# A change to a kernel

A Trainium2 kernel in raw Bass. Each change is traced through the code before it is run; then its result is given, and at the end why.

## The inputs

From the reference program:

~~~python
kernel_name = 'mk_vit_tower_d1_tok_img768_r4_f0a727'
~~~

The reference program's inputs, by name, type and shape:

~~~text
x: float32 [64, 3, 224, 224]
L0_tok_W_lin: float32 [192, 768]
L0_tok_b_lin: float32 [192]
L0_tok_cls_token: float32 [1, 192]
L0_attn_qkv_weight: float32 [576, 192]
L0_attn_proj_weight: float32 [192, 192]
L0_ffn_gate_weight: float32 [8, 192]
L0_ffn_gate_bias: float32 [8]
L0_ffn_w1: float32 [8, 128, 192]
L0_ffn_w2: float32 [8, 192, 128]
L0_ffn_w3: float32 [8, 128, 192]
L0_ffn_sw1: float32 [128, 192]
L0_ffn_sw2: float32 [192, 128]
L0_ffn_sw3: float32 [128, 192]
~~~

## The kernel

This version passes the check below. Parts that the changes do not touch are left out, as marked.

~~~python
from contextlib import ExitStack
import concourse.bass as bass
from concourse import mybir
F32 = mybir.dt.float32
F16 = mybir.dt.float16
ACT = mybir.ActivationFunctionType
ALU = mybir.AluOpType
AX = mybir.AxisListType
IMAGES = 64
CHANNELS, SIDE, GRID = 3, 224, 14
PS = SIDE // GRID
PATCHES = GRID * GRID
TOKENS = PATCHES + 1
PCHUNKS = CHANNELS * PS * PS // 128
TR = 99
SLOTS = 2 * TR
KEYS = (TR - 1, TR)
C = 192
KC = C // 2
HEADS, D = 12, 16
PAIRS = HEADS // 2
QUAD = 4
QUADS = HEADS // QUAD
QB = 32
VB = 32
EXPERTS, INTER = 8, 128
NE = EXPERTS + 1
EGROUPS = 4
TOTAL = IMAGES * TOKENS
LANES = 4
GT = 128 * LANES
FULL = TOTAL // GT
REST = (TOTAL - FULL * GT) // LANES
SX = 64.0
SW = 256.0
SS = SX * SW
SV = 16.0
SQ = 16.0
SA = 64.0
EPS = 1e-5
UNROLL = 8
HB = 8
def reached(value):
    return not isinstance(value, int) or value > 0
def settle(eng, settled):
    eng.sem_inc(settled, 1)
class Index:
    def __init__(self, i, c, unroll=UNROLL, limit=IMAGES):
        self.i, self.c, self.unroll, self.limit = i, c, unroll, limit
    def back(self, d):
        return Index(self.i, self.c - d, self.unroll, self.limit)
    @property
    def known(self):
        return isinstance(self.i, int)
    def active(self):
        return not self.known or 0 <= self.unroll * self.i + self.c < self.limit
    def times(self, per, plus=0):
        return self.i * (self.unroll * per) + (self.c * per + plus)
    def halves(self, per, plus=0):
        return self.i * (self.unroll // 2 * per) + (self.c // 2 * per + plus)
    def quarters(self, per, plus=0):
        return self.i * (self.unroll // 4 * per) + (self.c // 4 * per + plus)
    def mod(self, m):
        return self.c % m
def vit_layer(nc, xp, w_lin, bias_cls, w_qkv, w_proj, w_gate, gate_bias, w13, w2,
              ident, before4, before8, out):
    hidden_dram = nc.dram_tensor("hidden_dram", [IMAGES, TOKENS, C], F32).ap()
    with ExitStack() as ctx:
        def sb(name, shape, dt=F32):
            return ctx.enter_context(nc.sbuf_tensor(name, shape, dt))
        def sem(name):
            return ctx.enter_context(nc.semaphore(name))
        with ExitStack():
            def stage(name, shape):
                return sb(name, shape)
            def split_pair(name, shape):
                return sb(name + "_hi", shape, F16), sb(name + "_lo", shape, F16)
            qkv_hi, qkv_lo = split_pair("qkv", [KC, 2, 3 * C])
            proj_hi, proj_lo = split_pair("proj", [KC, 2, C])
            gate_hi, gate_lo = split_pair("gate", [KC, 2, EXPERTS])
            w13_hi, w13_lo = split_pair("w13", [KC, 2, NE, 2, INTER])
            w2_hi, w2_lo = split_pair("w2", [INTER, NE, C])
            id32 = sb("id32", [128, 128])
            biascls = sb("biascls", [TR, 2, C])
            gbias = sb("gbias", [128, LANES, EXPERTS])
            bef4 = sb("bef4", [128, EGROUPS, EGROUPS])
            bef8 = sb("bef8", [128, EXPERTS, EXPERTS])
            eps = sb("eps", [128, 1])
            minus_half = sb("minus_half", [128, LANES])
            eps_qk = sb("eps_qk", [128, 1])
            lin_f = stage("lin_f", [128, PCHUNKS, C])
            qkv_f = stage("qkv_f", [KC, 2, 3 * C])
            proj_f = stage("proj_f", [KC, 2, C])
            gate_f = stage("gate_f", [KC, 2, EXPERTS])
            w13_f = stage("w13_f", [KC, 2, NE, 2, INTER])
            w2_f = stage("w2_f", [INTER, NE, C])
            qk_mean = stage("qk_mean", [KC, 2, 2 * HEADS])
            weights = [(qkv_f, qkv_hi, qkv_lo, w_qkv),
                       (proj_f, proj_hi, proj_lo, w_proj), (gate_f, gate_hi, gate_lo, w_gate),
                       (w13_f, w13_hi, w13_lo, w13), (w2_f, w2_hi, w2_lo, w2)]
            others = [(lin_f, w_lin), (id32, ident), (biascls, bias_cls), (gbias, gate_bias), (bef4, before4), (bef8, before8)]
            xin = [sb(f"xin{p}", [128, PCHUNKS, SLOTS]) for p in range(4)]
            h = [sb(f"h{p}", [TR, 2, C]) for p in range(HB)]
            stats = sb("stats", [TR, 2, 6])
            meanvar = sb("meanvar", [TR, 2, 2])
            h_rstd = sb("h_rstd", [TR, 2])
            h_lnvar = sb("h_lnvar", [TR, 2])
            xnorm = sb("xnorm", [TR, 2, C])
            xT_hi = sb("xT_hi", [KC, 2, SLOTS], F16)
            xT_lo = sb("xT_lo", [KC, 2, SLOTS], F16)
            qk_sq = sb("qk_sq", [TR, 2 * HEADS, D])
            qk_var = sb("qk_var", [TR, 2 * HEADS])
            qk_lnvar = sb("qk_lnvar", [TR, 2 * HEADS])
            qk_rstd = sb("qk_rstd", [TR, 2 * HEADS])
            qk_norm = [sb(f"qk_norm{t}", [TR, 2 * HEADS, QB]) for t in range(2)]
            qT = [sb(f"qT{p}", [128, QUADS, SLOTS]) for p in range(2)]
            kT = [sb(f"kT{p}", [128, QUADS, SLOTS]) for p in range(2)]
            v = [sb(f"v{p}", [TR, 2, HEADS, VB]) for p in range(2)]
            prob = [sb(f"prob{q}", [TR, QUAD, 2, SLOTS]) for q in range(QUADS)]
            oT = [sb(f"oT{p}", [128, QUADS, SLOTS]) for p in range(2)]
            o_rden = sb("o_rden", [TR, 2, HEADS])
            o_norm = sb("o_norm", [TR, 2, C])
            onT_hi = sb("onT_hi", [KC, 2, SLOTS], F16)
            onT_lo = sb("onT_lo", [KC, 2, SLOTS], F16)
            h2 = [sb(f"h2{p}", [TR, 2, C]) for p in range(2)]
            w_loaded = [sem(f"w_loaded{n}") for n in range(len(weights))]
            consts_loaded = sem("consts_loaded")
            w_centred = sem("w_centred")
            w_hi_done = sem("w_hi_done")
            w_lo_done = sem("w_lo_done")
            consts_set = sem("consts_set")
            v_zeroed = sem("v_zeroed")
            with nc.Block() as block:
                @block.sync
                def _(sp):
                    for n, (f, _, _, dram) in enumerate(weights):
                        sp.dma_start(f[:], dram).then_inc(w_loaded[n], 16)
                    for tile, dram in others:
                        sp.dma_start(tile[:], dram).then_inc(consts_loaded, 16)
                    sp.wait_ge(consts_loaded, 16 * len(others))
                @block.scalar
                def _(act):
                    for n, (f, hi, _, _) in enumerate(weights):
                        act.wait_ge(w_loaded[n], 16)
                        if n == 0:
                            act.wait_ge(w_centred, 3)
                        act.activation(hi[:], f[:], ACT.Copy, scale=SW).then_inc(w_hi_done, 1)
                @block.vector
                def _(dve):
                    dve.wait_ge(w_loaded[0], 16)
                    for k in range(2):
                        qk = qkv_f[:, k, 0:2 * C].rearrange("p (h d) -> p h d", d=D)
                        dve.tensor_reduce(qk_mean[:, k, :], qk, AX.X, ALU.add).then_inc(w_centred, 1)
                    dve.wait_ge(w_centred, 2)
                    dve.tensor_scalar(qk_mean[:], qk_mean[:], 1.0 / D, None, ALU.mult).then_inc(w_lo_done, 1)
                    dve.wait_ge(w_lo_done, 1)
                    for k in range(2):
                        qk = qkv_f[:, k, 0:2 * C].rearrange("p (h d) -> p h d", d=D)
                        mean = qk_mean[:, k, :].unsqueeze(2).broadcast_to([KC, 2 * HEADS, D])
                        last = dve.tensor_tensor(qk, qk, mean, ALU.subtract)
                    last.then_inc(w_centred, 1)
                    for n, (f, hi, lo, _) in enumerate(weights):
                        dve.wait_ge(w_hi_done, n + 1)
                        dve.scalar_tensor_tensor(out=lo[:], in0=f[:], scalar=SW, in1=hi[:],
                                                 op0=ALU.mult, op1=ALU.subtract).then_inc(w_lo_done, 1)
                @block.gpsimd
                def _(pool):
                    pool.memset(eps[:], EPS)
                    pool.memset(minus_half[:], -0.5)
                    pool.memset(eps_qk[:], (SS / SQ) ** 2 * EPS)
                    for t in range(2):
                        pool.memset(qk_norm[t][:], 0.0)
                    for p in range(2):
                        pool.memset(v[p][:], 0.0).then_inc(v_zeroed, 1)
                    pool.wait_ge(v_zeroed, 2)
                    for p in range(2):
                        last = pool.memset(v[p][:].rearrange("p t h e -> p (t h) e")[:, :, D:D + 1], 1.0)
                    last.then_inc(consts_set, 1)
                    pool.wait_ge(consts_set, 1)
        phase_a(nc, xp, hidden_dram, sem, locals())
        phase_b(nc, hidden_dram, out, sem, sb, locals())
def phase_a(nc, xp, hidden_dram, sem, bufs):
    (lin_f, qkv_hi, qkv_lo, proj_hi, proj_lo, id32, biascls, eps, eps_qk, xin,
     h, stats, meanvar, h_rstd, h_lnvar, xnorm, xT_hi, xT_lo, qk_sq, qk_var, qk_lnvar, qk_rstd,
     qk_norm, qT, kT, v, prob, oT, o_rden, o_norm, onT_hi, onT_lo, h2) = (
        bufs[n] for n in (
            "lin_f qkv_hi qkv_lo proj_hi proj_lo id32 biascls eps eps_qk xin "
            "h stats meanvar h_rstd h_lnvar xnorm xT_hi xT_lo qk_sq qk_var qk_lnvar qk_rstd "
            "qk_norm qT kT v prob oT o_rden o_norm onT_hi onT_lo h2").split())
    with ExitStack() as ctx:
        def ps(name, shape, dt=F32):
            return ctx.enter_context(nc.psum_tensor(name, shape, dt))
        ps_hid = ps("ps_hid", [128, 512])
        ps_qk = ps("ps_qk", [128, 512])
        ps_mix = ps("ps_mix", [128, 512])
        ps_o = ps("ps_o", [128, 512])
        ps_sc = ps("ps_sc", [128, QUAD, 512])
        hid = ps_hid[0:TR, 0:2 * C].rearrange("p (t c) -> p t c", t=2)
        x_feat = ps_qk[0:KC, 0:2 * SLOTS].rearrange("p (k s) -> p k s", k=2)
        qk_ps = ps_qk[0:TR, 0:2 * C].rearrange("p (h d) -> p h d", d=D)
        qkT_ps = ps_mix[:, 0:QUADS * TR].rearrange("p (b s) -> p b s", s=TR)
        o_feat = ps_mix[0:KC, 0:2 * SLOTS].rearrange("p (k s) -> p k s", k=2)
        o_tok = ps_mix[0:TR, 0:QUADS * 128].rearrange("p (h e) -> p h e", e=VB)
        tok = ps_mix[0:TR, 0:2 * C].rearrange("p (t c) -> p t c", t=2)
        sc = ps_sc[0:TR, :, 0:2 * SLOTS].rearrange("p h (m s) -> p h m s", m=2)
        o_quad = ps_o[:, 0:SLOTS]
        x_in = [sem(f"x_in{p}") for p in range(4)]
        h2_out = [sem(f"h2_out{p}") for p in range(2)]
        hid_done, xT_done, qk_done, v_done = sem("hid_done"), sem("xT_done"), sem("qk_done"), sem("v_done")
        qkT_done, sc_done, av_done = sem("qkT_done"), sem("sc_done"), sem("av_done")
        otok_done, onT_done, proj_done = sem("otok_done"), sem("onT_done"), sem("proj_done")
        xThi_done, sq_done, exp_done = sem("xThi_done"), sem("sq_done"), sem("exp_done")
        qkT_out, v_set, oT_out, onThi_done = sem("qkT_out"), sem("v_set"), sem("oT_out"), sem("onThi_done")
        h_done, stats_done, mv_done = sem("h_done"), sem("stats_done"), sem("mv_done")
        xnorm_done, xTlo_done, qkvar_done, qknorm_done = (
            sem("xnorm_done"), sem("xTlo_done"), sem("qkvar_done"), sem("qknorm_done"))
        rden_done, onorm_done, onTlo_done, h2_done = (
            sem("rden_done"), sem("onorm_done"), sem("onTlo_done"), sem("h2_done"))
        hln_done, hrstd_done, qkln_done, qkrstd_done = (
            sem("hln_done"), sem("hrstd_done"), sem("qkln_done"), sem("qkrstd_done"))
        def run(fori, step):
            first = 1
            for k in range(first * UNROLL):
                step(Index(0, k))
            with fori(first, IMAGES // UNROLL) as i:
                for c in range(UNROLL):
                    step(Index(i, c))
            for k in range(IMAGES, IMAGES + 5):
                step(Index(0, k))
        block = ctx.enter_context(nc.Block())
        @block.sync
        def _(sp):
            def load(n):
                q = n.mod(4)
                if reached(n.times(1, -3)):
                    sp.wait_ge(hid_done, n.times(1, -3))
                sp.dma_start(xin[q][:], xp[n.times(1)]).then_inc(x_in[q], 16)
            def store(n):
                p = n.mod(2)
                sp.wait_ge(h2_done, n.times(1, 1))
                image = hidden_dram[n.times(1)]
                sp.dma_start(image[1:TOKENS].rearrange("(t p) c -> p t c", t=2),
                             h2[p][0:TR - 1, :, :]).then_inc(h2_out[p], 16)
                sp.dma_start(image[0:1], h2[p][TR - 1:TR, 1, :]).then_inc(h2_out[p], 16)
            def step(k):
                if k.active():
                    load(k)
                if k.back(5).active():
                    store(k.back(5))
            run(sp.Fori, step)
            for p in range(2):
                sp.wait_ge(h2_out[p], 32 * (IMAGES // 2))
        @block.tensor
        def _(pe):
            def products(outs, lhs, rhs, chunks):
                (lhs_hi, lhs_lo), (rhs_hi, rhs_lo) = lhs, rhs
                for k in range(chunks):
                    pe.matmul(outs, lhs_hi(k), rhs_hi(k), start=(k == 0), stop=False)
                    pe.matmul(outs, lhs_hi(k), rhs_lo(k), start=False, stop=False)
                    last = pe.matmul(outs, lhs_lo(k), rhs_hi(k), start=False, stop=(k == chunks - 1))
                return last
            def embed(n, part):
                q = n.mod(4)
                if part == 0:
                    pe.wait_ge(x_in[q], n.quarters(16, 16))
                    if reached(n.times(1)):
                        pe.wait_ge(h_done, n.times(1))
                    if reached(n.times(1, -1)):
                        pe.wait_ge(v_set, n.times(1, -1))
                for j in range(4 * part, 4 * part + 4):
                    t, k = j // PCHUNKS, j % PCHUNKS
                    last = pe.matmul(hid[:, t, :], xin[q][:, k, t * TR:(t + 1) * TR], lin_f[:, k, :],
                                     start=(k == 0), stop=(k == PCHUNKS - 1))
                if part == 2:
                    last.then_inc(hid_done, 1)
            def transpose_tokens(feat, src, done):
                for t in range(2):
                    for k in range(2):
                        last = pe.transpose(feat[:, k, t * TR:(t + 1) * TR], src[:, t, k * KC:(k + 1) * KC],
                                            id32[0:TR, 0:TR])
                last.then_inc(done, 1)
            def from_xT(outs, t, cols):
                s = slice(t * TR, (t + 1) * TR)
                return products(outs, (lambda k: xT_hi[:, k, s], lambda k: xT_lo[:, k, s]),
                                (lambda k: qkv_hi[:, k, cols], lambda k: qkv_lo[:, k, cols]), 2)
            def qk(n, t):
                if t == 0:
                    pe.wait_ge(xThi_done, n.times(1, 1))
                    pe.wait_ge(xTlo_done, n.times(1, 1))
                if reached(n.times(2, t)):
                    pe.wait_ge(qknorm_done, n.times(2, t))
                from_xT(ps_qk[0:TR, 0:2 * C], t, slice(0, 2 * C)).then_inc(qk_done, 1)
            def values(n, embedded):
                if embedded.active():
                    pe.wait_ge(h_done, embedded.times(1, 1))
                for t in range(2):
                    last = from_xT(hid[:, t, :], t, slice(2 * C, 3 * C))
                last.then_inc(v_done, 1)
            def transpose_qk(n, t, w):
                if w == 0:
                    pe.wait_ge(qknorm_done, n.times(2, t + 1))
                if reached(n.times(4, 2 * t + w)):
                    pe.wait_ge(qkT_out, n.times(4, 2 * t + w))
                part = qk_norm[t][:, w * HEADS:(w + 1) * HEADS, :].rearrange("p (b h) e -> p b (h e)", h=QUAD)
                for b in range(QUADS):
                    last = pe.transpose(qkT_ps[:, b, :], part[:, b, :], id32[0:TR, 0:TR])
                last.then_inc(qkT_done, 1)
            def scores(n, quad):
                p = n.mod(2)
                if quad == 0:
                    pe.wait_ge(qkT_out, n.times(4, 4))
                if reached(n.times(PAIRS, 2 * quad)):
                    pe.wait_ge(exp_done, n.times(PAIRS, 2 * quad))
                for m in range(2):
                    for place in range(QUAD):
                        rows = slice(QB * place, QB * place + QB)
                        last = pe.matmul(sc[:, place, m, :], kT[p][rows, quad, m * TR:(m + 1) * TR],
                                         qT[p][rows, quad, :], start=True, stop=True)
                last.then_inc(sc_done, 1)
            def attend(n, quad):
                p = n.mod(2)
                if quad == 0:
                    pe.wait_ge(v_set, n.times(1, 1))
# ... lines 324 to 332 left out
            def o_by_token(n, t, before, transposed):
                if t == 0:
                    pe.wait_ge(oT_out, n.times(QUADS, QUADS))
                    if before.active():
                        pe.wait_ge(h2_done, before.times(1, 1))
                else:
                    pe.wait_ge(onorm_done, n.times(2, 1))
                    if transposed.active():
                        pe.wait_ge(qkT_out, transposed.times(4, 1))
                for q in range(QUADS):
                    last = pe.transpose(ps_mix[0:TR, q * 128:(q + 1) * 128], oT[n.mod(2)][:, q, t * TR:(t + 1) * TR],
                                        id32[:])
                last.then_inc(otok_done, 1)
            def project(n):
                pe.wait_ge(onThi_done, n.times(1, 1))
                pe.wait_ge(onTlo_done, n.times(1, 1))
                for t in range(2):
                    s = slice(t * TR, (t + 1) * TR)
                    last = products(tok[:, t, :], (lambda k: onT_hi[:, k, s], lambda k: onT_lo[:, k, s]),
                                    (lambda k: proj_hi[:, k, :], lambda k: proj_lo[:, k, :]), 2)
                last.then_inc(proj_done, 1)
            def step(k):
                n1, n2, n3, n4, n5 = (k.back(d) for d in (1, 2, 3, 4, 5))
                if n4.active():
                    scores(n4, 2)
                    attend(n4, 1)
                if n3.active():
                    if n5.active():
                        pe.wait_ge(onorm_done, n5.times(2, 2))
                    transpose_qk(n3, 0, 1)
                if n2.active():
                    pe.wait_ge(xnorm_done, n2.times(1, 1))
                    if reached(n2.times(2)):
                        pe.wait_ge(qknorm_done, n2.times(2))
                    transpose_tokens(x_feat, xnorm, xT_done)
                if n1.active():
                    embed(n1, 1)
                if n3.active():
                    transpose_qk(n3, 1, 0)
                if n2.active():
                    qk(n2, 0)
                if n3.active():
                    transpose_qk(n3, 1, 1)
                if n1.active():
                    embed(n1, 2)
                if n3.active():
                    scores(n3, 0)
                if n5.active():
                    pe.wait_ge(onorm_done, n5.times(2, 2))
                    transpose_tokens(o_feat, o_norm, onT_done)
                if n4.active():
                    attend(n4, 2)
                if n2.active():
                    qk(n2, 1)
                if n5.active():
                    project(n5)
                if n3.active():
                    scores(n3, 1)
                    attend(n3, 0)
                if n4.active():
                    o_by_token(n4, 0, n5, n2)
                if n2.active():
                    values(n2, n1)
                    if n4.active():
                        pe.wait_ge(onorm_done, n4.times(2, 1))
                    transpose_qk(n2, 0, 0)
                if k.active():
                    embed(k, 0)
                if n4.active():
                    o_by_token(n4, 1, n5, n2)
            run(pe.Fori, step)
        @block.scalar
        def _(act):
            act.preload_act_table_set("natural_log_exp_and_others")
            def xT_out(n):
                act.wait_ge(xT_done, n.times(1, 1))
                if reached(n.times(1)):
                    act.wait_ge(v_done, n.times(1))
                act.activation(xT_hi[:], x_feat, ACT.Copy, scale=SX).then_inc(xThi_done, 1)
            def square(n, t):
                act.wait_ge(qk_done, n.times(2, t + 1))
                if reached(n.times(2, t)):
                    act.wait_ge(qkvar_done, n.times(2, t))
                act.activation(qk_sq[:], qk_ps, ACT.Square, scale=1.0 / SS).then_inc(sq_done, 1)
            def h_rstds(n):
                act.wait_ge(mv_done, n.times(2, 2))
                act.activation(h_lnvar[:], meanvar[:, :, 1], ACT.Ln, bias=eps[0:TR]).then_inc(hln_done, 1)
                act.wait_ge(hln_done, n.times(1, 1))
                act.activation(h_rstd[:], h_lnvar[:], ACT.Exp, scale=-0.5).then_inc(hrstd_done, 1)
            def qk_rstds(n, t):
                act.wait_ge(qkvar_done, n.times(2, t + 1))
                act.activation(qk_lnvar[:], qk_var[:], ACT.Ln, bias=eps_qk[0:TR],
                               scale=(SS / SQ) ** 2 / D).then_inc(qkln_done, 1)
                act.wait_ge(qkln_done, n.times(2, t + 1))
                act.activation(qk_rstd[:], qk_lnvar[:], ACT.Exp, scale=-0.5).then_inc(qkrstd_done, 1)
            def qT_copy(n, t):
                act.wait_ge(qkT_done, n.times(4, 2 * t + 1))
                if t == 0:
                    if reached(n.times(QUADS, -QUADS)):
                        act.wait_ge(sc_done, n.times(QUADS, -QUADS))
                act.activation(qT[n.mod(2)][:, :, t * TR:(t + 1) * TR], qkT_ps, ACT.Copy).then_inc(qkT_out, 1)
            def oT_copy(n, quad):
                act.wait_ge(av_done, n.times(QUADS, quad + 1))
                if quad == 0:
                    if reached(n.times(2, -2)):
                        act.wait_ge(otok_done, n.times(2, -2))
                act.activation(oT[n.mod(2)][:, quad, :], o_quad, ACT.Copy).then_inc(oT_out, 1)
            def exponent(n, quad, two):
                act.wait_ge(sc_done, n.times(QUADS, quad + 1))
                if two == 0:
                    if reached(n.times(QUADS, quad + 1 - QUADS)):
                        act.wait_ge(av_done, n.times(QUADS, quad + 1 - QUADS))
                places = slice(2 * two, 2 * two + 2)
                act.activation(prob[quad][:, places].rearrange("p h m s -> p h (m s)"),
                               ps_sc[0:TR, places, 0:2 * SLOTS], ACT.Exp,
                               scale=D ** -0.5 / (SQ * SQ)).then_inc(exp_done, 1)
            def onT_out(n):
                act.wait_ge(onT_done, n.times(1, 1))
                if reached(n.times(1)):
                    act.wait_ge(proj_done, n.times(1))
                act.activation(onT_hi[:], o_feat, ACT.Copy, scale=SX).then_inc(onThi_done, 1)
            def step(k):
                n1, n2, n3, n4, n5 = (k.back(d) for d in (1, 2, 3, 4, 5))
                if n4.active():
                    exponent(n4, 2, 0)
                    oT_copy(n4, 1)
                    exponent(n4, 2, 1)
                if n2.active():
                    xT_out(n2)
                if n3.active():
                    qT_copy(n3, 1)
                if n2.active():
                    square(n2, 0)
                    qk_rstds(n2, 0)
                if n3.active():
                    exponent(n3, 0, 0)
                if n5.active():
                    onT_out(n5)
                if n3.active():
                    exponent(n3, 0, 1)
                if n4.active():
                    oT_copy(n4, 2)
                if n1.active():
                    h_rstds(n1)
                if n2.active():
                    square(n2, 1)
                    qk_rstds(n2, 1)
                if n3.active():
                    exponent(n3, 1, 0)
                    oT_copy(n3, 0)
                    exponent(n3, 1, 1)
                if n2.active():
                    qT_copy(n2, 0)
            run(act.Fori, step)
        @block.vector
        def _(dve):
            settled = sem("dve_settled_a")
            def hidden(n):
                q = n.mod(HB)
                dve.wait_ge(hid_done, n.times(1, 1))
                if reached(n.times(1, 1 - HB)):
                    dve.wait_ge(h2_done, n.times(1, 1 - HB))
                dve.tensor_tensor(h[q][:], hid, biascls[:], ALU.add).then_inc(h_done, 1)
                dve.wait_ge(h_done, n.times(1, 1))
                for t in range(2):
                    dve.bn_stats(stats[:, t, :], h[q][:, t, :]).then_inc(stats_done, 1)
                dve.wait_ge(stats_done, n.times(2, 2))
                settle(dve, settled)
                for t in range(2):
                    dve.bn_aggr(meanvar[:, t, :], stats[:, t, :]).then_inc(mv_done, 1)
            def norm_hidden(n):
                dve.wait_ge(hrstd_done, n.times(1, 1))
                if reached(n.times(1)):
                    dve.wait_ge(xT_done, n.times(1))
                for t in range(2):
                    last = dve.tensor_scalar(xnorm[:, t, :], h[n.mod(HB)][:, t, :], meanvar[:, t, 0:1],
                                             h_rstd[:, t:t + 1], ALU.subtract, ALU.mult)
                last.then_inc(xnorm_done, 1)
            def xT_out(n):
                dve.wait_ge(xThi_done, n.times(1, 1))
                dve.scalar_tensor_tensor(out=xT_lo[:], in0=x_feat, scalar=SX, in1=xT_hi[:],
                                         op0=ALU.mult, op1=ALU.subtract).then_inc(xTlo_done, 1)
            def qk_variance(n, t):
                dve.wait_ge(sq_done, n.times(2, t + 1))
                dve.tensor_reduce(qk_var[:], qk_sq[:], AX.X, ALU.add).then_inc(qkvar_done, 1)
            def qk_normalise(n, t):
                dve.wait_ge(qkrstd_done, n.times(2, t + 1))
                if reached(n.times(4, 2 * t - 2)):
                    dve.wait_ge(qkT_done, n.times(4, 2 * t - 2))
                dve.tensor_tensor(qk_norm[t][:, :, 0:D], qk_ps,
                                  qk_rstd[:].unsqueeze(2).broadcast_to([TR, 2 * HEADS, D]),
                                  ALU.mult).then_inc(qknorm_done, 1)
            def kT_copy(n, t):
                dve.wait_ge(qkT_done, n.times(4, 2 * t + 2))
                if t == 0:
                    if reached(n.times(QUADS, -QUADS)):
                        dve.wait_ge(sc_done, n.times(QUADS, -QUADS))
                dve.tensor_copy(kT[n.mod(2)][:, :, t * TR:(t + 1) * TR], qkT_ps).then_inc(qkT_out, 1)
            def v_copy(n):
                p = n.mod(2)
                dve.wait_ge(v_done, n.times(1, 1))
                if reached(n.times(QUADS, -QUADS)):
                    dve.wait_ge(av_done, n.times(QUADS, -QUADS))
                own = v[p][:].rearrange("p t h e -> p (t h) e")[:, :, 0:D]
                dve.tensor_scalar(own, ps_hid[0:TR, 0:2 * C].rearrange("p (h d) -> p h d", d=D), 1.0 / SS, None,
                                  ALU.mult).then_inc(v_set, 1)
            def o_out(n, t):
                dve.wait_ge(otok_done, n.times(2, t + 1))
                dve.reciprocal(o_rden[:, t, :], o_tok[:, :, D]).then_inc(rden_done, 1)
                dve.wait_ge(rden_done, n.times(2, t + 1))
                if reached(n.times(1)):
                    dve.wait_ge(onT_done, n.times(1))
                dve.tensor_tensor(o_norm[:, t, :].rearrange("p (h d) -> p h d", d=D), o_tok[:, :, 0:D],
                                  o_rden[:, t, :].unsqueeze(2).broadcast_to([TR, HEADS, D]),
                                  ALU.mult).then_inc(onorm_done, 1)
            def onT_out(n):
                dve.wait_ge(onThi_done, n.times(1, 1))
                dve.scalar_tensor_tensor(out=onT_lo[:], in0=o_feat, scalar=SX, in1=onT_hi[:],
                                         op0=ALU.mult, op1=ALU.subtract).then_inc(onTlo_done, 1)
            def residual(n):
                p = n.mod(2)
                dve.wait_ge(proj_done, n.times(1, 1))
                if reached(n.halves(32)):
                    dve.wait_ge(h2_out[p], n.halves(32))
                dve.scalar_tensor_tensor(out=h2[p][:], in0=tok, scalar=1.0 / SS, in1=h[n.mod(HB)][:],
                                         op0=ALU.mult, op1=ALU.add).then_inc(h2_done, 1)
            def step(k):
                n1, n2, n3, n4, n5 = (k.back(d) for d in (1, 2, 3, 4, 5))
                if n5.active():
                    o_out(n5, 1)
                if n3.active():
                    kT_copy(n3, 0)
                if n2.active():
                    xT_out(n2)
                if n2.active():
                    qk_variance(n2, 0)
                if n3.active():
                    kT_copy(n3, 1)
                if n2.active():
                    qk_normalise(n2, 0)
                if n1.active():
                    hidden(n1)
                if n5.active():
                    onT_out(n5)
                if n1.active():
                    norm_hidden(n1)
                if n2.active():
                    qk_variance(n2, 1)
                    qk_normalise(n2, 1)
                if n5.active():
                    residual(n5)
                if n4.active():
                    o_out(n4, 0)
                if n2.active():
                    v_copy(n2)
            run(dve.Fori, step)
def phase_b(nc, hidden_dram, out, sem, sb, bufs):
    w13_hi, w13_lo, w2_hi, w2_lo, gate_hi, gate_lo, id32, gbias, bef4, bef8, minus_half = (
        bufs[n] for n in "w13_hi w13_lo w2_hi w2_lo gate_hi gate_lo id32 gbias bef4 bef8 minus_half".split())
    with ExitStack() as ctx:
        def ps(name, shape, dt=F32):
            return ctx.enter_context(nc.psum_tensor(name, shape, dt))
        T, E, G = LANES, EXPERTS, EGROUPS
# ... lines 596 to 601 left out
        bnorm = sb("bnorm", [128, T, C])
        yT_hi = [sb(f"yT_hi{p}", [KC, 2, GT], F16) for p in range(2)]
        yT_lo = [sb(f"yT_lo{p}", [KC, 2, GT], F16) for p in range(2)]
        act1 = [sb(f"act1{p}", [INTER, GT]) for p in range(2)]
        inner = [sb(f"inner{p}", [INTER, GT]) for p in range(3)]
        in_hi = [sb(f"in_hi{p}", [INTER, GT], F16) for p in range(3)]
        in_lo = [sb(f"in_lo{p}", [INTER, GT], F16) for p in range(3)]
        half = sb("half", [128, T, E])
# ... lines 610 to 641 left out
        LAST = FULL
        GROUPS_B = FULL + 1
        def rows_of(g):
            return REST if g.known and g.i * 2 + g.c == LAST else 128
        def full(dram):
            return dram[0:FULL * GT].rearrange("(g p t) c -> g p t c", p=128, t=T)
        def part(dram, g):
            if rows_of(g) == 128:
                return full(dram)[g.times(1)]
            return dram[FULL * GT:TOTAL].rearrange("(p t) c -> p t c", t=T)
        def run(fori, body):
            def at(i, c):
                return Index(i, c, 2, GROUPS_B)
            for g in range(3):
                body(at(0, g))
            with fori(1, (FULL - 4) // 2) as i:
                for c in (1, 2):
                    body(at(i, c))
            for g in range(FULL - 3, FULL + 1):
                body(at(0, g))
        block = ctx.enter_context(nc.Block())
        @block.sync
        def _(sp):
            def load(g):
                p = g.mod(2)
                if reached(g.times(2 * NE, 2 - 4 * NE)):
                    sp.wait_ge(acc_done, g.times(2 * NE, 2 - 4 * NE))
                sp.dma_start(hin[p][0:rows_of(g)], part(tokens_in, g)).then_inc(h_in[p], 16)
            def store(g):
                p = g.mod(2)
                sp.wait_ge(acc_done, g.times(2 * NE, 2 * NE))
                sp.dma_start(part(tokens_out, g), acc[p][0:rows_of(g)]).then_inc(acc_out[p], 16)
            load(Index(0, 0, 2, GROUPS_B))
            load(Index(0, 1, 2, GROUPS_B))
            def body(g):
                if g.back(-2).active():
                    load(g.back(-2))
                store(g)
            run(sp.Fori, body)
            sp.wait_ge(acc_out[0], 16 * (FULL // 2 + 1))
            sp.wait_ge(acc_out[1], 16 * (FULL // 2))
        @block.tensor
        def _(pe):
            def transposes(g):
                R = rows_of(g)
# ... lines 687 to 755 left out
        def _(act):
            def yT_out(g):
                N, p = T * rows_of(g), g.mod(2)
                act.wait_ge(yT_done, g.times(1, 1))
                for k in range(2):
                    act.activation(yT_hi[p][:, k, 0:N], ps_x[k][0:KC, 0:N], ACT.Copy,
                                   scale=SX).then_inc(yThi_done, 1)
            def gate_out(g):
                R = rows_of(g)
                act.wait_ge(gate_done, g.times(1, 1))
                act.activation(half[0:R], ps_x[0][0:R, 0:T * E].rearrange("p (t e) -> p t e", e=E), ACT.Tanh,
                               scale=0.5 / SS).then_inc(tanh_done, 1)
            def silu(g, e):
                N, b = T * rows_of(g), (g.c + e) % 2
                act.wait_ge(inner_done, g.times(NE, e + 1))
                if reached(g.times(NE, e - 1)):
                    act.wait_ge(mul_done, g.times(NE, e - 1))
                act.activation(act1[b][:, 0:N], ps_h1[b][:, 0:N], ACT.Silu, scale=1.0 / SS).then_inc(silu_done, 1)
            def inner_first(g, e):
                N, b = T * rows_of(g), e % 3
                act.wait_ge(mul_done, g.times(NE, e + 1))
                if reached(g.times(2 * NE, 2 * e - 4)):
                    act.wait_ge(y_done, g.times(2 * NE, 2 * e - 4))
                act.activation(in_hi[b][:, 0:N], inner[b][:, 0:N], ACT.Copy).then_inc(inhi_done, 1)
            first = Index(0, 0, 2, GROUPS_B)
            yT_out(first)
            gate_out(first)
            def body(g):
                following = g.back(-1)
                for e in range(NE):
                    silu(g, e)
                    inner_first(g, e)
                    if e == 3 and following.active():
                        yT_out(following)
                    if e == 5 and following.active():
                        gate_out(following)
            run(act.Fori, body)
        @block.vector
        def _(dve):
            settled = sem("dve_settled_b")
            def stats_of(g):
                R, p = rows_of(g), g.mod(2)
                dve.wait_ge(h_in[p], g.halves(16, 16))
                for t in range(T):
                    dve.bn_stats(bstats[0:R, t, :], hin[p][0:R, t, :]).then_inc(bst_done, 1)
                dve.wait_ge(bst_done, g.times(T, T))
                settle(dve, settled)
                for t in range(T):
                    dve.bn_aggr(bmv[0:R, t, :], bstats[0:R, t, :]).then_inc(bmv_done, 1)
# ... lines 805 to 813 left out
            def yT_out(g):
                N, p = T * rows_of(g), g.mod(2)
                for k in range(2):
                    dve.wait_ge(yThi_done, g.times(2, k + 1))
                    dve.scalar_tensor_tensor(out=yT_lo[p][:, k, 0:N], in0=ps_x[k][0:KC, 0:N], scalar=SX,
                                             in1=yT_hi[p][:, k, 0:N], op0=ALU.mult,
                                             op1=ALU.subtract).then_inc(yTlo_done, 1)
            ROUTE_STEPS = 19
            ROUTE_PARTS = (0, 3, 7, 11, 15, ROUTE_STEPS)
            def route(g, part_no):
# ... lines 824 to 826 left out
                def then(ins):
                    n[0] += 1
                    ins.then_inc(route_step, 1)
                    dve.wait_ge(route_step, g.times(ROUTE_STEPS, n[0]))
# ... lines 831 to 862 left out
                if part_no == 4:
# ... lines 864 to 868 left out
                    dve.tensor_tensor(comb[p][r], wsel[r], rden[r].unsqueeze(2).broadcast_to([R, T, E]),
                                      ALU.mult).then_inc(route_done, 1)
                assert n[0] == ROUTE_PARTS[part_no + 1]
            def multiply(g, e):
                N, b = T * rows_of(g), (g.c + e) % 2
                dve.wait_ge(silu_done, g.times(NE, e + 1))
                if reached(g.times(NE, e - 2)):
                    dve.wait_ge(inlo_done, g.times(NE, e - 2))
                dve.scalar_tensor_tensor(out=inner[e % 3][:, 0:N], in0=ps_h3[b][:, 0:N], scalar=SA / SS,
                                         in1=act1[b][:, 0:N], op0=ALU.mult, op1=ALU.mult).then_inc(mul_done, 1)
            def inner_rest(g, e):
                N, b = T * rows_of(g), e % 3
                dve.wait_ge(inhi_done, g.times(NE, e + 1))
                dve.tensor_tensor(in_lo[b][:, 0:N], inner[b][:, 0:N], in_hi[b][:, 0:N],
                                  ALU.subtract).then_inc(inlo_done, 1)
            def accumulate(g, e):
                R, p = rows_of(g), g.mod(2)
# ... lines 886 to 909 left out
            normalise(first)
            yT_out(first)
            for part_no in range(3):
                route(first, part_no)
            def body(g):
                following = g.back(-1)
# ... lines 916 to 942 left out
        def _(pool):
            settled = sem("pool_settled_b")
            def rstds(g):
                R = rows_of(g)
                pool.wait_ge(bmv_done, g.times(T, T))
                settle(pool, settled)
                pool.tensor_scalar(bvareps[0:R], bmv[0:R, :, 1], EPS, None, ALU.add).then_inc(bve_done, 1)
                pool.wait_ge(bve_done, g.times(1, 1))
                pool.tensor_tensor(brstd[0:R], bvareps[0:R], minus_half[0:R], ALU.pow).then_inc(brstd_done, 1)
            rstds(Index(0, 0, 2, GROUPS_B))
            def body(g):
                if g.back(-1).active():
                    rstds(g.back(-1))
            run(pool.Fori, body)
def kernel(x, L0_tok_W_lin, L0_tok_b_lin, L0_tok_cls_token, L0_attn_qkv_weight, L0_attn_proj_weight,
           L0_ffn_gate_weight, L0_ffn_gate_bias, L0_ffn_w1, L0_ffn_w2, L0_ffn_w3, L0_ffn_sw1, L0_ffn_sw2,
           L0_ffn_sw3):
    import numpy as np
    import concourse.bacc as bacc
    from concourse.bass_utils import run_bass_kernel_spmd
    pixels = np.asarray(x).reshape(IMAGES, CHANNELS, GRID, PS, GRID, PS).transpose(0, 1, 3, 5, 2, 4)
    pixels = pixels.reshape(IMAGES, PCHUNKS, 128, PATCHES).transpose(0, 2, 1, 3)
    xp = np.zeros((IMAGES, 128, PCHUNKS, SLOTS), np.float32)
    xp[..., 0:TR] = pixels[..., 0:TR]
    xp[..., TR:SLOTS - 1] = pixels[..., TR - 1:PATCHES]
    def chunked(w, rows):
        w = np.asarray(w).T
        return np.ascontiguousarray(w.reshape(w.shape[0] // rows, rows, w.shape[1]).transpose(1, 0, 2))
    bias_cls = np.empty((TR, 2, C), np.float32)
    bias_cls[:] = np.asarray(L0_tok_b_lin)
    bias_cls[TR - 1, 1] = np.asarray(L0_tok_cls_token)[0]
    w1 = np.concatenate([np.asarray(L0_ffn_w1), np.asarray(L0_ffn_sw1)[None]])
    w3 = np.concatenate([np.asarray(L0_ffn_w3), np.asarray(L0_ffn_sw3)[None]])
    w2 = np.concatenate([np.asarray(L0_ffn_w2), np.asarray(L0_ffn_sw2)[None]])
    w13 = np.stack([w1, w3], 1).reshape(NE, 2, INTER, 2, KC).transpose(4, 3, 0, 1, 2)
    gate_bias = np.empty((128, LANES, EXPERTS), np.float32)
    gate_bias[:] = np.asarray(L0_ffn_gate_bias)
    def before(m):
        return np.ascontiguousarray(np.broadcast_to(np.tril(np.ones((m, m), np.float32), -1), (128, m, m)))
    arrays = {
        "xp": xp, "w_lin": chunked(L0_tok_W_lin, 128), "bias_cls": bias_cls,
        "w_qkv": chunked(L0_attn_qkv_weight, KC), "w_proj": chunked(L0_attn_proj_weight, KC),
        "w_gate": chunked(L0_ffn_gate_weight, KC), "gate_bias": gate_bias,
        "w13": np.ascontiguousarray(w13), "w2": np.ascontiguousarray(w2.transpose(2, 0, 1)),
        "ident": np.eye(128, dtype=np.float32), "before4": before(EGROUPS), "before8": before(EXPERTS),
    }
    nc = bacc.Bacc("TRN2", target_bir_lowering=False, num_devices=1)
    ins = [nc.dram_tensor(n, a.shape, F32, kind="ExternalInput").ap() for n, a in arrays.items()]
    out = nc.dram_tensor("out", (IMAGES, TOKENS, C), F32, kind="ExternalOutput").ap()
    vit_layer(nc, *ins, out)
    r = run_bass_kernel_spmd(nc, [arrays], core_ids=[0])
    return r.results[0]["out"]
~~~

## The check

Each version is built for the chip and then run in the instruction-level simulator with its race detector on. The run must end, and the outputs must be finite and agree with the reference within bounds. A version can fail by a data race, a semaphore race, a deadlock, NaN or inf, wrong values, a read of memory that it has not written, or a refusal by the build. The simulator fills memory that was never written with NaN and refuses most reads of bytes that still belong to an earlier tile.

## Change 1, to the kernel above

~~~diff
--- before.py
+++ after.py
@@ -75,8 +75,8 @@
                 return sb(name, shape)
             def split_pair(name, shape):
                 return sb(name + "_hi", shape, F16), sb(name + "_lo", shape, F16)
-            qkv_hi, qkv_lo = split_pair("qkv", [KC, 2, 3 * C])
-            proj_hi, proj_lo = split_pair("proj", [KC, 2, C])
+            qkv_hi, qkv_lo = split_pair("qkv", [128, 2, 3 * C])
+            proj_hi, proj_lo = split_pair("proj", [128, 2, C])
             gate_hi, gate_lo = split_pair("gate", [KC, 2, EXPERTS])
             w13_hi, w13_lo = split_pair("w13", [KC, 2, NE, 2, INTER])
             w2_hi, w2_lo = split_pair("w2", [INTER, NE, C])
@@ -89,15 +89,16 @@
             minus_half = sb("minus_half", [128, LANES])
             eps_qk = sb("eps_qk", [128, 1])
             lin_f = stage("lin_f", [128, PCHUNKS, C])
-            qkv_f = stage("qkv_f", [KC, 2, 3 * C])
-            proj_f = stage("proj_f", [KC, 2, C])
+            qkv_f = stage("qkv_f", [128, 2, 3 * C])
+            proj_f = stage("proj_f", [128, 2, C])
             gate_f = stage("gate_f", [KC, 2, EXPERTS])
             w13_f = stage("w13_f", [KC, 2, NE, 2, INTER])
             w2_f = stage("w2_f", [INTER, NE, C])
-            qk_mean = stage("qk_mean", [KC, 2, 2 * HEADS])
+            qk_mean = stage("qk_mean", [128, 2, 2 * HEADS])
             weights = [(qkv_f, qkv_hi, qkv_lo, w_qkv),
                        (proj_f, proj_hi, proj_lo, w_proj), (gate_f, gate_hi, gate_lo, w_gate),
                        (w13_f, w13_hi, w13_lo, w13), (w2_f, w2_hi, w2_lo, w2)]
+            tailed = [qkv_f, proj_f]
             others = [(lin_f, w_lin), (id32, ident), (biascls, bias_cls), (gbias, gate_bias), (bef4, before4), (bef8, before8)]
             xin = [sb(f"xin{p}", [128, PCHUNKS, SLOTS]) for p in range(4)]
             h = [sb(f"h{p}", [TR, 2, C]) for p in range(HB)]
@@ -105,9 +106,9 @@
             meanvar = sb("meanvar", [TR, 2, 2])
             h_rstd = sb("h_rstd", [TR, 2])
             h_lnvar = sb("h_lnvar", [TR, 2])
-            xnorm = sb("xnorm", [TR, 2, C])
-            xT_hi = sb("xT_hi", [KC, 2, SLOTS], F16)
-            xT_lo = sb("xT_lo", [KC, 2, SLOTS], F16)
+            xnorm = sb("xnorm", [TR, 2, 256])
+            xT_hi = sb("xT_hi", [128, 2, SLOTS], F16)
+            xT_lo = sb("xT_lo", [128, 2, SLOTS], F16)
             qk_sq = sb("qk_sq", [TR, 2 * HEADS, D])
             qk_var = sb("qk_var", [TR, 2 * HEADS])
             qk_lnvar = sb("qk_lnvar", [TR, 2 * HEADS])
@@ -119,9 +120,9 @@
             prob = [sb(f"prob{q}", [TR, QUAD, 2, SLOTS]) for q in range(QUADS)]
             oT = [sb(f"oT{p}", [128, QUADS, SLOTS]) for p in range(2)]
             o_rden = sb("o_rden", [TR, 2, HEADS])
-            o_norm = sb("o_norm", [TR, 2, C])
-            onT_hi = sb("onT_hi", [KC, 2, SLOTS], F16)
-            onT_lo = sb("onT_lo", [KC, 2, SLOTS], F16)
+            o_norm = sb("o_norm", [TR, 2, 256])
+            onT_hi = sb("onT_hi", [128, 2, SLOTS], F16)
+            onT_lo = sb("onT_lo", [128, 2, SLOTS], F16)
             h2 = [sb(f"h2{p}", [TR, 2, C]) for p in range(2)]
             w_loaded = [sem(f"w_loaded{n}") for n in range(len(weights))]
             consts_loaded = sem("consts_loaded")
@@ -156,13 +157,22 @@
                     dve.wait_ge(w_lo_done, 1)
                     for k in range(2):
                         qk = qkv_f[:, k, 0:2 * C].rearrange("p (h d) -> p h d", d=D)
-                        mean = qk_mean[:, k, :].unsqueeze(2).broadcast_to([KC, 2 * HEADS, D])
+                        mean = qk_mean[:, k, :].unsqueeze(2).broadcast_to([128, 2 * HEADS, D])
                         last = dve.tensor_tensor(qk, qk, mean, ALU.subtract)
                     last.then_inc(w_centred, 1)
                     for n, (f, hi, lo, _) in enumerate(weights):
                         dve.wait_ge(w_hi_done, n + 1)
-                        dve.scalar_tensor_tensor(out=lo[:], in0=f[:], scalar=SW, in1=hi[:],
-                                                 op0=ALU.mult, op1=ALU.subtract).then_inc(w_lo_done, 1)
+                        if f in tailed:
+                            dve.scalar_tensor_tensor(out=lo[:, 0], in0=f[:, 0], scalar=SW, in1=hi[:, 0],
+                                                     op0=ALU.mult, op1=ALU.subtract)
+                            dve.tensor_copy(lo[0:64, 1], hi[0:64, 1])
+                            dve.memset(lo[64:128, 1], 0.0)
+                            dve.scalar_tensor_tensor(out=hi[64:128, 1], in0=f[64:128, 1], scalar=SW,
+                                                     in1=hi[64:128, 1], op0=ALU.mult,
+                                                     op1=ALU.subtract).then_inc(w_lo_done, 1)
+                        else:
+                            dve.scalar_tensor_tensor(out=lo[:], in0=f[:], scalar=SW, in1=hi[:],
+                                                     op0=ALU.mult, op1=ALU.subtract).then_inc(w_lo_done, 1)
                 @block.gpsimd
                 def _(pool):
                     pool.memset(eps[:], EPS)
@@ -196,10 +206,10 @@
         ps_o = ps("ps_o", [128, 512])
         ps_sc = ps("ps_sc", [128, QUAD, 512])
         hid = ps_hid[0:TR, 0:2 * C].rearrange("p (t c) -> p t c", t=2)
-        x_feat = ps_qk[0:KC, 0:2 * SLOTS].rearrange("p (k s) -> p k s", k=2)
+        x_feat = ps_qk[:, 0:2 * SLOTS].rearrange("p (k s) -> p k s", k=2)
         qk_ps = ps_qk[0:TR, 0:2 * C].rearrange("p (h d) -> p h d", d=D)
         qkT_ps = ps_mix[:, 0:QUADS * TR].rearrange("p (b s) -> p b s", s=TR)
-        o_feat = ps_mix[0:KC, 0:2 * SLOTS].rearrange("p (k s) -> p k s", k=2)
+        o_feat = ps_mix[:, 0:2 * SLOTS].rearrange("p (k s) -> p k s", k=2)
         o_tok = ps_mix[0:TR, 0:QUADS * 128].rearrange("p (h e) -> p h e", e=VB)
         tok = ps_mix[0:TR, 0:2 * C].rearrange("p (t c) -> p t c", t=2)
         sc = ps_sc[0:TR, :, 0:2 * SLOTS].rearrange("p h (m s) -> p h m s", m=2)
@@ -219,7 +229,7 @@
         hln_done, hrstd_done, qkln_done, qkrstd_done = (
             sem("hln_done"), sem("hrstd_done"), sem("qkln_done"), sem("qkrstd_done"))
         def run(fori, step):
-            first = 1
+            first = 2
             for k in range(first * UNROLL):
                 step(Index(0, k))
             with fori(first, IMAGES // UNROLL) as i:
@@ -252,13 +262,12 @@
                 sp.wait_ge(h2_out[p], 32 * (IMAGES // 2))
         @block.tensor
         def _(pe):
-            def products(outs, lhs, rhs, chunks):
-                (lhs_hi, lhs_lo), (rhs_hi, rhs_lo) = lhs, rhs
-                for k in range(chunks):
-                    pe.matmul(outs, lhs_hi(k), rhs_hi(k), start=(k == 0), stop=False)
-                    pe.matmul(outs, lhs_hi(k), rhs_lo(k), start=False, stop=False)
-                    last = pe.matmul(outs, lhs_lo(k), rhs_hi(k), start=False, stop=(k == chunks - 1))
-                return last
+            def products(outs, lhs_hi, lhs_lo, rhs_hi, rhs_lo):
+                pe.matmul(outs, lhs_hi[:, 0], rhs_hi[:, 0], start=True, stop=False)
+                pe.matmul(outs, lhs_hi[:, 0], rhs_lo[:, 0], start=False, stop=False)
+                pe.matmul(outs, lhs_lo[:, 0], rhs_hi[:, 0], start=False, stop=False)
+                pe.matmul(outs, lhs_hi[:, 1], rhs_hi[:, 1], start=False, stop=False)
+                return pe.matmul(outs, lhs_lo[:, 1], rhs_lo[:, 1], start=False, stop=True)
             def embed(n, part):
                 q = n.mod(4)
                 if part == 0:
@@ -276,13 +285,12 @@
             def transpose_tokens(feat, src, done):
                 for t in range(2):
                     for k in range(2):
-                        last = pe.transpose(feat[:, k, t * TR:(t + 1) * TR], src[:, t, k * KC:(k + 1) * KC],
+                        last = pe.transpose(feat[:, k, t * TR:(t + 1) * TR], src[:, t, k * 128:(k + 1) * 128],
                                             id32[0:TR, 0:TR])
                 last.then_inc(done, 1)
             def from_xT(outs, t, cols):
                 s = slice(t * TR, (t + 1) * TR)
-                return products(outs, (lambda k: xT_hi[:, k, s], lambda k: xT_lo[:, k, s]),
-                                (lambda k: qkv_hi[:, k, cols], lambda k: qkv_lo[:, k, cols]), 2)
+                return products(outs, xT_hi[:, :, s], xT_lo[:, :, s], qkv_hi[:, :, cols], qkv_lo[:, :, cols])
             def qk(n, t):
                 if t == 0:
                     pe.wait_ge(xThi_done, n.times(1, 1))
@@ -348,8 +356,7 @@
                 pe.wait_ge(onTlo_done, n.times(1, 1))
                 for t in range(2):
                     s = slice(t * TR, (t + 1) * TR)
-                    last = products(tok[:, t, :], (lambda k: onT_hi[:, k, s], lambda k: onT_lo[:, k, s]),
-                                    (lambda k: proj_hi[:, k, :], lambda k: proj_lo[:, k, :]), 2)
+                    last = products(tok[:, t, :], onT_hi[:, :, s], onT_lo[:, :, s], proj_hi, proj_lo)
                 last.then_inc(proj_done, 1)
             def step(k):
                 n1, n2, n3, n4, n5 = (k.back(d) for d in (1, 2, 3, 4, 5))
@@ -505,7 +512,9 @@
                 if reached(n.times(1)):
                     dve.wait_ge(xT_done, n.times(1))
                 for t in range(2):
-                    last = dve.tensor_scalar(xnorm[:, t, :], h[n.mod(HB)][:, t, :], meanvar[:, t, 0:1],
+                    dve.tensor_scalar(xnorm[:, t, 0:C], h[n.mod(HB)][:, t, :], meanvar[:, t, 0:1],
+                                      h_rstd[:, t:t + 1], ALU.subtract, ALU.mult)
+                    last = dve.tensor_scalar(xnorm[:, t, C:256], h[n.mod(HB)][:, t, 128:C], meanvar[:, t, 0:1],
                                              h_rstd[:, t:t + 1], ALU.subtract, ALU.mult)
                 last.then_inc(xnorm_done, 1)
             def xT_out(n):
@@ -542,9 +551,12 @@
                 dve.wait_ge(rden_done, n.times(2, t + 1))
                 if reached(n.times(1)):
                     dve.wait_ge(onT_done, n.times(1))
-                dve.tensor_tensor(o_norm[:, t, :].rearrange("p (h d) -> p h d", d=D), o_tok[:, :, 0:D],
-                                  o_rden[:, t, :].unsqueeze(2).broadcast_to([TR, HEADS, D]),
-                                  ALU.mult).then_inc(onorm_done, 1)
+                for first, heads in ((0, HEADS), (C, HEADS - 8)):
+                    last = dve.tensor_tensor(
+                        o_norm[:, t, first:first + heads * D].rearrange("p (h d) -> p h d", d=D),
+                        o_tok[:, HEADS - heads:HEADS, 0:D],
+                        o_rden[:, t, HEADS - heads:HEADS].unsqueeze(2).broadcast_to([TR, heads, D]), ALU.mult)
+                last.then_inc(onorm_done, 1)
             def onT_out(n):
                 dve.wait_ge(onThi_done, n.times(1, 1))
                 dve.scalar_tensor_tensor(out=onT_lo[:], in0=o_feat, scalar=SX, in1=onT_hi[:],
@@ -968,6 +980,9 @@
     def chunked(w, rows):
         w = np.asarray(w).T
         return np.ascontiguousarray(w.reshape(w.shape[0] // rows, rows, w.shape[1]).transpose(1, 0, 2))
+    def tailed(w):
+        w = np.asarray(w).T
+        return np.ascontiguousarray(np.stack([w[0:128], np.concatenate([w[128:C], w[128:C]])], 1))
     bias_cls = np.empty((TR, 2, C), np.float32)
     bias_cls[:] = np.asarray(L0_tok_b_lin)
     bias_cls[TR - 1, 1] = np.asarray(L0_tok_cls_token)[0]
@@ -981,7 +996,7 @@
         return np.ascontiguousarray(np.broadcast_to(np.tril(np.ones((m, m), np.float32), -1), (128, m, m)))
     arrays = {
         "xp": xp, "w_lin": chunked(L0_tok_W_lin, 128), "bias_cls": bias_cls,
-        "w_qkv": chunked(L0_attn_qkv_weight, KC), "w_proj": chunked(L0_attn_proj_weight, KC),
+        "w_qkv": tailed(L0_attn_qkv_weight), "w_proj": tailed(L0_attn_proj_weight),
         "w_gate": chunked(L0_ffn_gate_weight, KC), "gate_bias": gate_bias,
         "w13": np.ascontiguousarray(w13), "w2": np.ascontiguousarray(w2.transpose(2, 0, 1)),
         "ident": np.eye(128, dtype=np.float32), "before4": before(EGROUPS), "before8": before(EXPERTS),
~~~

### Trace

1. The diff, hunk by hunk.
   - `qkv_hi/lo`, `proj_hi/lo`, `qkv_f`, `proj_f`, `qk_mean`: partitions 96 to 128. New Python list `tailed = [qkv_f, proj_f]`.
   - `xnorm`, `o_norm`: free size 2x192 to 2x256. `xT_hi/lo`, `onT_hi/lo`: 96 to 128 partitions.
   - Setup on the Vector engine: the mean broadcasts over 128 partitions; for two weights, four instructions replace one, and the last rewrites `hi[64:128, 1]`.
   - `x_feat` (ps_qk) and `o_feat` (ps_mix): all 128 partitions.
   - `run`: `first` 1 to 2.
   - `products`: six matmuls become five. `transpose_tokens` takes 128-column slices.
   - `norm_hidden` and `o_out`: a second write fills columns 192:256.
   - Host: `tailed(w)` builds the two weight arrays.

2. Host shapes. `w.T` for qkv is [192, 576]. `np.stack([w[0:128], concat(w[128:192], w[128:192])], 1)` gives [128, 2, 576], matching `qkv_f`. Projection gives [128, 2, 192], matching `proj_f`. Chunk 1 holds features 128..191 on rows 0..63 and again on rows 64..127. Gate and w13 keep `chunked(..., KC)` and 96-row tiles.

3. Is the split still right? Scalar writes `hi = fp16(256 f)` on all 128 rows. Vector then leaves, in chunk 1: `lo[0:64] = hi[0:64]` (Whi), `lo[64:128] = 0`, `hi[64:128] = 256 f - hi` (Wlo). With the left operand's chunk 1 carrying the tail features twice, `lhs_hi[:, 1] x rhs_hi[:, 1]` gives xhi·Whi + xhi·Wlo, and `lhs_lo[:, 1] x rhs_lo[:, 1]` gives xlo·Whi + 0. Chunk 0 keeps its three products. These are the old three terms over all 192 features, so the values hold if the duplication holds.

4. Is the duplication in the activations correct? `xnorm[:, t, 0:C]` gets features 0..191; `xnorm[:, t, C:256]` gets `h[..., 128:C]`, 64 columns. Slice k=1 is columns 128:256, the tail twice. In `o_out`, the pairs are (0, 12) and (192, 4): the second writes columns 192:256 from heads 8..11, which are features 128..191. Every column of 256 is written for both t before a transpose; nothing is left unwritten. The transposes write [128, 99] for each of four (t, k), filling columns 0..395 of 128 partitions, so both converters read written data.

5. Setup hazards. Does the in-place `hi[64:128, 1]` write race with Scalar? `dve.wait_ge(w_hi_done, n + 1)` follows Scalar's write of that tensor, and Scalar never touches it again. Does it race with the preceding `tensor_copy(lo[0:64, 1], hi[0:64, 1])`? The copy reads partitions 0..63, the write covers 64..127: disjoint. `memset` covers `lo[64:128, 1]` and the first instruction `lo[:, 0]`: disjoint too. No later instruction of the four reads an output of an earlier one. The in-place instruction reads and writes the same element at the same position, with an fp32 source, so no shifted overlap exists. Its two SBUF inputs both start at partition 64, the same quadrant, so the hang rule for Vector inputs in the Trainium skill (the Vector engine page) is not met. `f` for n=0 was centred: Scalar waited `w_centred >= 3` before raising `w_hi_done`, and Vector waits on that. `w_lo_done` still rises once per weight; its only wait is for 1, before this loop.

6. Does `f in tailed` select wrongly? `in` tries identity first, so qkv_f and proj_f match. The other three are distinct handles with other names and shapes; nothing printed makes them equal. If one did match, gate's 96 partitions would fail at `hi[64:128]`, but no printed line suggests it.

7. `qk_mean`: both reduces cover 128 rows and the scaling waits `w_centred >= 2`; the subtraction waits `w_lo_done >= 1`. The broadcast [128, 24, 16] matches the view of `qkv_f`. Duplicate rows get the same mean.

8. ps_qk with the fourth quadrant. `x_feat` now covers partitions 96..127; `qk_ps` covers 0..98. Image n transposes wait `xnorm_done >= n+1` and `qknorm_done >= 2n`, so both readings of `qk_ps` for image n-1 are over (the Square read precedes that normalise through sq, qkvar and qkrstd). Scalar reads after `xT_done`, Vector after `xThi_done`, and `qk(n, 0)` waits both `xThi_done` and `xTlo_done` at n+1. For n=0: 1, then 1 and 1. For n=63: 64 and 64. The bank never has two engines in it here.

9. ps_mix. `o_feat` transposes wait `onorm_done >= 2n+2`. The previous user at that point is `transpose_qk(n3, 1, 1)`, read by `kT_copy`; is that read awaited? With k=10, n5=5, n3=7: `scores(7, 0)` waits `qkT_out >= 4*7+4 = 32` before the `o_feat` transposes. All four copies of image 7 are done. The wider partitions were already used by `qkT_ps` on the same instructions. Then Scalar and Vector convert in sequence, `project` waits `onThi_done` and `onTlo_done`, and `o_by_token(n4, 0)` waits `h2_done >= 6`. That holds.

10. Write-after-read on the enlarged operands. `norm_hidden(n)` waits `xT_done >= n`: image n-1's reads are over before both new writes. `xT_hi` waits `v_done >= n`; `xT_lo` follows `xThi_done`. `o_out(n, ·)` waits `onT_done >= n`; `onT_hi` waits `proj_done >= n`. Both unincremented writes come before `last` on Vector. Vector's queue is strict FIFO by the Trainium skill (the PSUM page), and its held-instruction account does not let a later one overtake; the kept code signals two-part `norm_hidden` writes through `last` likewise. The new `o_out` second read of `o_tok` sits before the increment that releases ps_mix. `o_rden` was awaited through `rden_done`.

11. Accumulation bits. Each five-matmul group starts with `start=True` and no other start falls inside it. For `tok`, t=0 closes before t=1 clears the bank's bits, and no later add goes to t=0. K=128 and M=99 are within the array, N is at most 384 fp32 within one bank.

12. The loop. Static steps are k=0..15, then i=2..7, c=0..7 give k=16..63, then 64..68. That is 69 steps, once each. In the loop, `back(5)` at i=2, c=0 is image 11: mod(2) of -5 is 1, halves(32) = 2*128 + (-3)*32 = 160 = 32*5, right for image 11. `h` waits `h2_done >= n-7`, positive. `times` at i=7 c=7 gives 63. All engines share `run`, so counts agree.

13. Space. Only `xnorm` and `o_norm` grow in the free direction, 512 bytes each; the partition growth costs nothing since all 128 are reserved anyway. The printed tiles come to about 186 KB (186,000 bytes), and phase B's remaining tiles are left out, so a total cannot be formed; growth is 1 KiB.

14. Left out: `attend` in part, and phase B bodies. Phase B takes none of the re-laid tensors.

15. Weighing. No fault was found. The riskiest new access is the in-place write of `hi[64:128, 1]`, closed by `dve.wait_ge(w_hi_done, n + 1)` and by disjoint partitions from the copy before it. Next is the duplicated tail in `o_norm`, closed by the `(C, HEADS - 8)` pair before `last.then_inc(onorm_done, 1)`. A small doubt remains over unprinted space. The forecast is a pass.

Verdict before the run: it passes the check (chance of passing: 91 in 100).

### Result

The version passed the check. It also gave the right result on a Trainium2 chip.

## Why change 1 passed

A near version failed with a data race:

~~~text
RaceCondition: Serialization hazard (Pool instruction with Q7 core 0 writing SBUF partitions 64-79 then Pool instruction with Q7 core 4 writing SBUF partitions 64-79): the earlier instruction is Pool instruction #6 and engine Pool is only synchronized with Pool instructions through #4 when the current instruction issues; two Q7 cores both reading, or both writing, the same 16 SBUF partitions at the same time can corrupt data and hang the Pool engine (seen on trn2 hardware). Make the Pool engine wait for the earlier instruction's completion before it issues the current one.
Earlier instruction:
I-104 :  PL Memset out=[dt.float16@proj_lo_set+24768:[[384, 64], [1, 192]]] mode=Const constant=0 
[cut]
~~~

From that version to this one:

~~~diff
--- before.py
+++ after.py
@@ -167,4 +167,5 @@
                                                      op0=ALU.mult, op1=ALU.subtract)
                             dve.tensor_copy(lo[0:64, 1], hi[0:64, 1])
+                            dve.memset(lo[64:128, 1], 0.0)
                             dve.scalar_tensor_tensor(out=hi[64:128, 1], in0=f[64:128, 1], scalar=SW,
                                                      in1=hi[64:128, 1], op0=ALU.mult,
@@ -175,7 +176,4 @@
                 @block.gpsimd
                 def _(pool):
-                    for f, _, lo, _ in weights:
-                        if f in tailed:
-                            pool.memset(lo[64:128, 1], 0.0)
                     pool.memset(eps[:], EPS)
                     pool.memset(minus_half[:], -0.5)
~~~

The riskiest place is who zeroes `lo[64:128, 1]`. Here it is `dve.memset(lo[64:128, 1], 0.0)` on the Vector engine, between a copy to `lo[0:64, 1]` and an in-place write of `hi[64:128, 1]`. The bytes are disjoint, and `dve.wait_ge(w_hi_done, n + 1)` puts Scalar's write of `hi` first.

The near version issued that memset from Pool, ahead of `pool.memset(eps[:], EPS)`. The message states the deciding rule: two Q7 cores may not both write the same 16 SBUF partitions at once, and Pool must wait between them. Cores are counted from the operand's start partition. For an operand starting at 64, core 0 has partitions 64-79; for one starting at 0, core 4 has them. The message names the `proj_lo` memset as the earlier instruction, Pool #6, with Pool synchronised only through #4. The later one is cut off; likely it is the `eps` memset, next in the code and starting at 0. No wait separated them.

In the passing version every printed Pool operand starts at partition 0: `eps`, `minus_half`, `eps_qk`, `qk_norm`, `v`, and later the `[0:R]` slices. Each core therefore keeps its own partitions throughout.

The product sum survives because `hi[64:128, 1]` holds the low weight part against the repeated feature tail, and the zeros remove the low-by-low term.

The trace in hindsight. Steps 3 to 5 decided it: the terms add up, the tail is fully written, and the four setup writes do not clash. The Pool core map was not examined, though no Pool line changed.

Step 2, "Gate and w13 keep `chunked(..., KC)`": only the gate does. `w13` is built by `np.stack`, `reshape` and `transpose`, and the change leaves that alone. The 96-row tiles are right for both.

Step 10, "Both unincremented writes": `norm_hidden` now has three before its `last`, and each `o_out` call has one of its multiply writes. The same step leans on "the kept code signals two-part `norm_hidden` writes through `last` likewise", which is a precedent that passed the check, not a rule of the chip.

Step 13, "186,000 bytes": the printed tiles sum to 187,384 bytes, 159,608 up to `h2` and 27,776 in phase B. The unprinted tiles left space open; the build settles that doubt. Step 14 rightly set `attend` and phase B bodies aside.

To carry over. When a setup write covers only upper partitions, check which engine issues it: on Pool, a write starting at 64 beside a write starting at 0 that reaches those partitions puts different Q7 cores on the same partitions and needs a completion wait or an explicit drain between them.
